# A change to a kernel

A Trainium2 kernel in raw Bass. Each change is traced through the code before it is run; then its result is given, and at the end why.

## The inputs

The reference program's inputs, by name, type and shape:

~~~text
x: float32 [4, 512, 512]
ctx_512: float32 [4, 1601, 128]
L0_attn_wq: float32 [512, 512]
L0_attn_wk: float32 [512, 256]
L0_attn_wv: float32 [512, 256]
L0_attn_wo: float32 [512, 512]
L0_xattn_Wq: float32 [512, 512]
L0_xattn_Wkv_expand: float32 [1024, 128]
L0_xattn_Wout: float32 [512, 512]
L0_ffn_weight1: bfloat16 [1408, 512]
L0_ffn_weight2: bfloat16 [1408, 512]
L0_ffn_weight3: bfloat16 [512, 1408]
~~~

## The kernel

This version passes the check below. Parts that the changes do not touch are left out, as marked.

~~~python
from contextlib import ExitStack
import concourse.bass as bass
from concourse import mybir
F32, F32R, BF16, I32 = mybir.dt.float32, mybir.dt.float32r, mybir.dt.bfloat16, mybir.dt.int32
ALU = mybir.AluOpType
ACT = mybir.ActivationFunctionType
AX = mybir.AxisListType
P = 128
B, S, D = 4, 512, 512
NH, HD = 16, 32
NP = NH // 2
KT = D // P
TT = S // P
# ... lines 14 to 26 left out
    def __init__(self, eng, sem, base=0):
        self.eng, self.sem, self.base, self.n = eng, sem, base, 0
# ... lines 29 to 36 left out
def crossed(b):
    return b >= B
def made(b, p):
# ... lines 40 to 43 left out
    return ({1: ["x0"], 2: ["x1"], 3: ["q0"], 4: ["k0"], 5: ["k1"], 6: ["q1"]} if crossed(b) else
            {2: ["q0"], 3: ["k0"], 4: ["q1"], 6: ["v0"]}).get(p, [])
NW, NB4, CB = 3, FF * D // 64, FF * D // 64 // P
WCOLS = NW * FF * KT
CW, PIECE = 352, 704
# ... lines 49 to 55 stand in the diff
    for b in range(1, NB):
        for p in range(NP):
# ... lines 58 to 61 left out
ROUND_STEPS = round_steps()
# ... lines 63 to 71 stand in the diff
def halved(b, p):
    if b == 0 and p < 2:
        return 1, p
    if p == NP - 1 and b + 2 < B:
# ... lines 76 to 83 left out
def values_of(b):
    return ["v0", "v1"] if crossed(b) else ["v0"]
def after(b, p, by):
    b, p = b + (p + by) // NP, (p + by) % NP
# ... lines 88 to 94 stand in the diff
            if after(b, p, 1):
                order.append(("rows", *after(b, p, 1)))
            if crossed(b) and p == 0:
                order += [("raw", b, what) for what in values_of(b)]
            order += [("exp", b, p, 2), ("exp", b, p, 3)]
            mid, end = rounds_of(b, p)
            if p == 1 and b > 0:
                order.append(("out", b - 1, 0))
                if mid is not None:
# ... lines 104 to 110 stand in the diff
            if end is not None:
                order.append(("round", end))
    return order + [("out", NB - 1, k) for k in range(2)]
def decoder_layer(nc, xs_dram, xt_dram, ctx_dram, w_self, w_cross, rope_dram, w_nat, w_t, nf_steps, nf_limits,
# ... lines 115 to 122 left out
    SB = 88
# ... lines 124 to 150 left out
    def pairs(b, p):
        return b * NP + p
# ... lines 153 to 158 left out
    with ctx:
        def sb(name, shape, dt):
            return ctx.enter_context(nc.sbuf_tensor(f"att_{name}", shape, dt))
        def sem(name):
            return ctx.enter_context(nc.semaphore(f"att_{name}"))
        cmask = nc.alloc_sbuf_tensor_at("att_cmask", [P, S], BF16, offset=(nc.sbuf_base + 31) // 32 * 32 + 4 * (2 * 1536 + 768))
        wh, wl = (sb(f"w_{n}", [P, KT, 1536], F32R) for n in ("hi", "lo"))
        xin = sb("x_in", [P, 2, S], F32)
        xh, xl = (sb(f"x_{n}", [P, KT, S], F32R) for n in ("hi", "lo"))
# ... lines 168 to 171 left out
        qh = sb("q_hi", [P, KT, S], F32R)
        ql = sb("q_lo", [P, KT, S], F32R)
        rsw = nc.alloc_sbuf_tensor_at("att_swapped", [P, 2, S], F32, offset=nc.sbuf_base + 8 * S)[:, :, :]
        kh = sb("k_hi", [P, KT, S], F32R)
        rsum = nc.alloc_sbuf_tensor_at("att_turned", [P, 2, S], F32, offset=nc.sbuf_base + 8 * S)[:, :, :]
        kl = sb("k_lo", [P, KT, S], F32R)
        vv = sb("v", [P, TT, 512], F32)
        w3_last = nc.alloc_sbuf_tensor_at("ffn_w3_last", [P, S], F32R, offset=nc.sbuf_base)
        raw = sb("raw", [P, 1024], F32)
# ... lines 181 to 188 left out
        pvr = sb("pv_raw", [P, 2, S], F32)
# ... lines 190 to 199 left out
        ident = sb("ident", [P, P], F32)
# ... lines 201 to 204 left out
        def part(of, at, width, dt=F32):
# ... lines 206 to 217 left out
        nat3 = [part(t, 0, 2816, BF16) for t in (vv[:, :, :].rearrange("p t c -> p (t c)"), zone)]
# ... lines 219 to 227 left out
        w0 = part(pt, 0, 3072).rearrange("p (k c) -> p k c", k=KT)
        wv0 = stage[:, :].rearrange("p (k c) -> p k c", k=KT)
# ... lines 230 to 239 left out
        PIECES_F = [((wh, wl)[w][:, i, 0:1024], E * w + 1024 * i, 1024, E * (w + 1)) for w, i in EARLY]
# ... lines 241 to 254 left out
        sco = ctx.enter_context(nc.psum_tensor("att_scores", [P, 2, 512], F32))
        stt = ctx.enter_context(nc.psum_tensor("att_scores_T", [P, 2, 1024], F32))
        pv = ctx.enter_context(nc.psum_tensor("att_pv", [P, 2, 512], F32))
        tab_in, const_ok, cst = sem("tab_in"), sem("const_ok"), sem("cst")
# ... lines 259 to 265 left out
        stk = [sem(f"stack_in{s}") for s in range(SLOTS)]
        mro = [sem(f"mrow_in{s}") for s in range(SLOTS)]
        sc_full, sc_free = sem("sc_full"), sem("sc_free")
        st_full, st_free = sem("st_full"), sem("st_free")
        out_free = sem("out_free")
        pv_half, pv_done, pv_free = sem("pv_half"), sem("pv_done"), sem("pv_free")
        o_over, o_div, o_hi, o_ok, res_in = sem("o_over_sums"), sem("o_divided"), sem("o_hi_ok"), sem("o_ok"), sem("res_in")
# ... lines 273 to 279 stand in the diff
        q1_swapped, q1_cos, q1_sin, q1_sum, max_free = (sem(n) for n in ("q1_swapped", "q1_cos", "q1_sin", "q1_sum", "max_free"))
        nat_in = [sem(f"nat_in{i}") for i in range(4)]
        scal_ok, tot_ok, rec_ok, scaln_ok, flat_out, sc_in = (sem(n) for n in (
            "scal_ok", "tot_ok", "rec_ok", "scaln_ok", "flat_out", "sc_in"))
        dq_ok, flatq_out, dqn_in, dqf_ok, rec_out, dq_out, nfc_in = (sem(n) for n in (
            "dq_ok", "flatq_out", "dqn_in", "dqf_ok", "rec_out", "dq_out", "nfc_in"))
        piece_in, piece_x = sem("piece_in"), sem("piece_x")
# ... lines 287 to 309 left out
        def wait_freed(eng, unit):
            by = {"out": out_free, "round": round_ok, "max": max_free, "first": first_in}
            eng.wait_ge(by[unit[0]] if unit[0] in by else st_free, FREED[unit])
# ... lines 313 to 323 left out
        def _(sp):
# ... lines 325 to 371 left out
            def store_round(u):
                r, at = u % 4, slice(CHUNK * (u // 4), CHUNK * (u // 4) + CHUNK)
# ... lines 374 to 377 left out
            def scaler_rows(i):
                lo, hi = ((0, FIRST_ROWS), (FIRST_ROWS, WCOLS // CHUNK))[i]
# ... lines 380 to 387 left out
            def load_residual(b, t):
                sp.wait_ge(y_out, 16 * b)
                if b == 0:
                    sp.wait_ge(scal_ok, 4)
# ... lines 392 to 394 left out
            for h in range(2):
# ... lines 396 to 405 stand in the diff
            for p in range(2, SLOTS):
                load_stacks(0, p)
            for w in range(2):
                sp.dma_start(nat12[:, w, :], w_nat[w]).then_inc(nat_in[2 + w], 16)
            sp.dma_start(nsteps[:, :], nf_steps).then_inc(nfc_in, 16)
            sp.dma_start(limits[:, :], nf_limits).then_inc(nfc_in, 16)
            for b in range(NB):
                for p in range(NP):
                    if (b, p) == (B - 1, 5):
                        store_round(SELF_ROUNDS - 1)
                        for done in piece_out:
                            sp.wait_ge(done, 8 * PIECES)
                    nxt = after(b, p, SLOTS - 1)
# ... lines 419 to 425 stand in the diff
                                         rec_t[:, P * w:P * w + P]).then_inc(rec_out, 16)
# ... lines 427 to 494 left out
        def _(pool):
# ... lines 496 to 506 left out
            pool.affine_select(out=ident[:, :], in_=ident[:, :], compare_op=ALU.not_equal, fill=1.0,
                               base=0, pattern=[[-1, P]], channel_multiplier=1).then_inc(const_ok, 1)
            pool.wait_ge(const_ok, 1)
            pool.memset(ones[:, :], 1.0).then_inc(const_ok, 1)
            pool.wait_ge(const_ok, 2)
            pool.memset(kst[96:97, 0, :, :].bitcast(F32), -1.0).then_inc(const_ok, 1)
# ... lines 513 to 521 stand in the diff
                pool.tensor_tensor(lo[:, g, :], rsum[:, j % 2, :], hi[:, g, :].bitcast(F32), ALU.subtract).then_inc(first_lo, 1)
            def lo_of_x(b, h):
                pool.wait_ge(x_hi, x_half(b, h))
                v = slice(2 * h, 2 * h + 2)
                pool.tensor_tensor(xl[:, v, :], xin[:, :, :], xh[:, v, :].bitcast(F32), ALU.subtract).then_inc(x_lo, 1)
# ... lines 527 to 530 left out
            def load_piece(i):
                if i == 0:
                    pool.wait_ge(rec_out, 16 * NW)
                else:
                    pool.wait_ge(piece_x, i)
                if i >= 2:
                    pool.wait_ge(piece_out[i % 2], 16 * (i // 2))
                at = slice(PIECE * i, PIECE * i + PIECE)
                pool.dma_start(xp[i % 2], w_t[:, at]).then_inc(piece_in, 16)
                for h in range(2):
                    pool.dma_start(recb[64 * h:64 * h + 64], rec_dram[h:h + 1, at].broadcast_to([64, PIECE])).then_inc(piece_in, 16)
            def divide(i):
                pool.wait_ge(piece_in, 48 * (i + 1))
                pool.tensor_tensor(xp[i % 2], xp[i % 2], recb, ALU.mult).then_inc(piece_x, 1)
            def store_piece(i):
                pool.wait_ge(piece_x, i + 1)
                pool.dma_start(x_nf[:, PIECE * i:PIECE * i + PIECE], xp[i % 2]).then_inc(piece_out[i % 2], 16)
            def split_turned(unit):
                b, what = unit[1:]
                hi, lo = (qh, ql) if what[0] == "q" else (kh, kl)
# ... lines 551 to 558 left out
            def rotate(unit):
# ... lines 560 to 565 left out
                pool.tensor_tensor(rsum, raw[:, :].rearrange("p (a c) -> p a c", a=2), cos, ALU.mult).then_inc(cosine, 1)
                pool.wait_ge(swapped, u + 1)
                pool.wait_ge(cosine, u + 1)
                pool.tensor_tensor(rsw, rsw, sin, ALU.mult).then_inc(sine, 1)
                pool.wait_ge(sine, u + 1)
# ... lines 571 to 578 stand in the diff
                    pool.wait_ge(o_ok, G)
                pool.tensor_tensor(pvr[:, 0, :], pvr[:, 0, :], turn[:, :], ALU.mult).then_inc(o_div, 1)
                pool.wait_ge(o_div, G + 1)
                pool.tensor_copy(oh[:, G % KT, :], pvr[:, 0, :]).then_inc(o_hi, 1)
                pool.wait_ge(o_hi, G + 1)
                pool.tensor_tensor(ol[:, G % KT, :], pvr[:, 0, :], oh[:, G % KT, :].bitcast(F32), ALU.subtract).then_inc(o_ok, 1)
# ... lines 585 to 594 stand in the diff
                lo_of_half(j)
# ... lines 596 to 598 left out
            pool.tensor_tensor(pvr[:, :, :], pvr[:, :, :], cos, ALU.mult).then_inc(q1_cos, 1)
# ... lines 600 to 607 left out
            def keep_causal(b, p, u):
                h, r = u // 2, u % 2
                at, every = 1536 * r + 1024 * h, (512, 384)[h]
# ... lines 611 to 616 left out
            def ffn_load(k):
                to, at, width, upto = PIECES_F[k]
# ... lines 619 to 625 left out
            def ffn_convert(k):
                to, at, width, upto = PIECES_F[k]
# ... lines 628 to 639 left out
            for b in range(NB):
                for p in range(NP):
                    if crossed(b):
                        keep_causal(b, p, 0)
# ... lines 644 to 650 stand in the diff
                            lo_of_weights(h, wl[:, 2 * h:2 * h + 2, 256:768], src, wh[:, 2 * h:2 * h + 2, 256:768])
# ... lines 652 to 656 left out
                    if (b, p) == (0, 0):
                        for h in range(2):
# ... lines 659 to 672 stand in the diff
                        pool.wait_ge(flatq_out, 16)
                        for w in range(NW):
                            pool.dma_start(by_row(dqn, w), flat_rows(flatq, w)).then_inc(dqn_in, 16)
                    if crossed(b + 1) and p in (1, 2):
                        nxt = (b + 1, 1) if p == 1 else (b + 2, 0)
                        pool.wait_ge(st_full, AT["raw", b + 1, f"x{p - 1}"] + 1)
# ... lines 679 to 699 left out
                    def turn_next():
                        if not crossed(b + 1):
                            for what in made(b + 1, p - 1):
                                if what[0] != "v":
                                    split_turned(("raw", b + 1, what))
                            for what in made(b + 1, p):
                                if what[0] != "v":
# ... lines 707 to 721 stand in the diff
                        pool.wait_ge(piece_out[0], 8 * PIECES)
# ... lines 723 to 735 left out
        def _(pe):
            T = nc.tensor
# ... lines 738 to 742 left out
            def products(out, a_hi, a_lo, b_hi, b_lo, start, stop):
                T.matmul(out, a_hi, b_hi, start=start, stop=False)
                T.matmul(out, a_hi, b_lo, start=False, stop=False)
                return T.matmul(out, a_lo, b_hi, start=False, stop=stop)
            def maxima(b, p, t):
                s = p % SLOTS
                if t == 0:
                    pe.wait_ge(stk[s], STK[b, p])
                n, each = unit_of(b, p, t), crossed(b) and (b, p, t) != (B, 0, 0)
                if n > 0 and not each:
                    pe.wait_ge(sc_free, n)
                width = max(256, P * (t + 1)) if crossed(b) else S
                for r in range(2):
                    if each:
                        pe.wait_ge(sc_free, n - 1 + r)
                    last = T.matmul(sco[:, r, 0:width], qst[0:96, s, r, P * t:P * t + P],
                                    kst[0:96, r if crossed(b) else 0, s, 0:width], start=True, stop=True)
                    if crossed(b) or r == 1:
                        last.then_inc(sc_full, 1)
            def first_maxima(t):
                if t == 0:
                    pe.wait_ge(stk[0], STK[0, 0])
                bank = bank_for(("max", t))
                for r in range(2):
# ... lines 767 to 772 stand in the diff
                    pe.wait_ge(max_free, TT)
                else:
                    pe.wait_ge(sc_free, unit_of(b, p, TT))
                T.transpose(bank[0:8, 0:P], mx[:, p % 2, :], ident[:, :]).then_inc(st_full, 1)
            def scores(b, p, u):
# ... lines 778 to 783 left out
                for i in range(2):
                    t = 2 * h + i
                    q0, at = ((0, 0), (128, 512), (256, 0), (256, 256))[t] if crossed(b) else (0, 512 * i)
# ... lines 787 to 789 left out
            def weigh(b, p, t):
                if t == 0:
                    if crossed(b):
# ... lines 793 to 799 stand in the diff
                    if crossed(b):
                        pe.wait_ge(kept, kept_of(b, p, 3))
                    wait_freed(pe, ("exp", b, p, 3))
                q0, at = halves_of(b)[t]
# ... lines 804 to 822 left out
            def wait_input(b, what):
                if crossed(b) and what[0] in "kv":
                    pe.wait_ge(c_split, b - B + 1)
                    if b == B:
                        pe.wait_ge(w_lo, 4)
                elif crossed(b):
                    pe.wait_ge(cut, CUT.index(("raw", b, "x1")) + 1)
                    if b == B:
                        pe.wait_ge(w_lo, 2)
                elif b > 0:
                    pe.wait_ge(x_lo, x_half(b, 1))
                else:
                    pe.wait_ge(x0_lo, 2)
# ... lines 836 to 843 stand in the diff
                bank = bank_for(unit) if i == 0 else stt[:, AT[unit] % 2, :]
                wait_input(b, what)
                kc = 1 if crossed(b) and k else KT
                for kt in range(kc):
                    s, c = (wk_at if k else wq_at)(b, kt, g0 + i)
                    a_hi, a_lo = (chi[:, :], clo[:, :]) if crossed(b) and k else (xh[:, kt, :], xl[:, kt, :])
                    last = products(bank[:, 512 * i:512 * i + 512], wh[:, s, c:c + P], wl[:, s, c:c + P],
                                    a_hi, a_lo, kt == 0, kt == kc - 1)
                if i == 1:
# ... lines 853 to 866 stand in the diff
                bank = bank_for(unit) if i == 0 else stt[:, AT[unit] % 2, :]
                wait_input(b, "v")
                n = 1 if crossed(b) else 2
                for j in range(n * i, n * i + n):
                    t = 2 * u + j
                    if crossed(b):
                        at = slice(512 * j, 512 * j + 512)
                        last = products(bank[:, at].rearrange("p (a c) -> p a c", a=2), chi[:, P * t:P * t + P], clo[:, P * t:P * t + P],
                                        wh[:, 0:2, 768:1024], wl[:, 0:2, 768:1024], True, True)
                    else:
                        for kt in range(KT):
                            last = products(bank[:, 256 * j:256 * j + 256], xh[:, kt, P * t:P * t + P], xl[:, kt, P * t:P * t + P],
# ... lines 879 to 884 stand in the diff
                    pe.wait_ge(w_lo, 6)
# ... lines 886 to 911 left out
            def make(b, whats, half):
                if not whats:
                    return
                what, i = (whats[half], (0, 1)) if len(whats) == 2 else (whats[0], (half,))
                for j in i:
                    if what[0] == "x":
                        turn_x(b, int(what[1]), j)
                    elif what[0] == "v":
# ... lines 920 to 937 stand in the diff
                    back, turn1, fore = (after(b, p, by) for by in (-1, 1, LEAD))
# ... lines 939 to 974 left out
                    if fore and (whats or p == 1):
                        maxima(*fore, 3)
                    if not ahead:
                        weigh(b, p, 0)
# ... lines 979 to 985 stand in the diff
                        pe.wait_ge(rec_ok, 1)
# ... lines 987 to 1000 left out
            def ffn_hidden(n, f):
                hi, lo = fx[n % 2]
# ... lines 1003 to 1063 left out
        @block.scalar
# ... lines 1065 to 1070 stand in the diff
                    u = int(what[1])
                    if crossed(b):
                        act.wait_ge(pv_done, pairs(b, 0))
                        A.activation(vv[:, 2 * u:2 * u + 2, :].rearrange("p a c -> p (a c)"), bank, ACT.Copy).then_inc(st_free, 1)
# ... lines 1075 to 1082 stand in the diff
                if what[0] == "x":
# ... lines 1084 to 1087 left out
                elif crossed(b):
                    hi, g0 = qh if what[0] == "q" else kh, 2 * int(what[1])
# ... lines 1090 to 1122 left out
            def copy_first(j):
                bank = wait_full(act, ("first", j // 2))
                if j >= 2:
                    act.wait_ge(first_read, j - 1)
                A.activation(raw[:, 512 * (j % 2):512 * (j % 2) + 512], bank[:, 512 * (j % 2):512 * (j % 2) + 512], ACT.Copy).then_inc(first_in, 1)
# ... lines 1128 to 1138 left out
            def copy_scalers(unit, to, width):
                bank = wait_full(act, unit)
                A.activation(to, bank[0:to.shape[0], 0:width], ACT.Copy).then_inc(st_free, 1)
            def exponential(b, p, u):
                bank = wait_full(act, ("exp", b, p, u))
                h, r = u // 2, u % 2
                if r == 0 and pairs(b, p) > 0:
                    act.wait_ge(pv_done if h else pv_half, pairs(b, p))
                if (b, p, u) == (B, 0, 1):
# ... lines 1148 to 1155 stand in the diff
                A.activation(probs_of(b, r)[:, 1024 * h:1024 * h + w], bank[:, 0:w], ACT.Exp, scale=SCALE).then_inc(st_free, 1)
            def copy_weighed(G):
                act.wait_ge(pv_done, 2 * G + 2)
                if G > 0:
                    act.wait_ge(o_ok, G)
                else:
                    act.wait_ge(first_lo, 5)
                A.activation(pvr[:, :, :], pv[:, :, :], ACT.Copy).then_inc(pv_free, 1)
            def hi_of_weights(out, whole):
                A.activation(out, whole, ACT.Copy).then_inc(w_hi, 1)
            for h in range(2):
                act.wait_ge(x0_in[h], 16)
# ... lines 1168 to 1176 stand in the diff
            load_rows(0, 0)
            evacuate(0, "v0")
            act.wait_ge(wo0_in, 16)
            for h in range(2):
                A.activation(wh[:, 2 * h:2 * h + 2, 1024:1536], wo0[:, 2 * h:2 * h + 2, :], ACT.Copy).then_inc(wo0_hi, 1)
            for b in range(NB):
                for p in range(NP):
                    turn1, (mid, end) = after(b, p, 1), rounds_of(b, p)
                    mine = scalar_passes(end) if end is not None else ()
# ... lines 1186 to 1215 left out
                    if (b, p) == (B, 6):
                        act.wait_ge(wo_in, 16)
                        for h in range(2):
                            k = slice(2 * h, 2 * h + 2)
# ... lines 1220 to 1226 stand in the diff
                        copy_scalers(("dq",), dq_t, NW * P)
            copy_weighed(pairs(NB, 0) // 2 - 1)
# ... lines 1229 to 1253 left out
        def _(dve):
# ... lines 1255 to 1263 left out
            def cut_raw(b, what):
# ... lines 1265 to 1274 left out
                hi, lo = (qh, ql) if what[0] == "q" else (kh, kl)
# ... lines 1276 to 1284 left out
            def turn_first(p):
                for what in made(1, p):
# ... lines 1287 to 1293 stand in the diff
                dve.wait_ge(tab_in, 16)
# ... lines 1295 to 1300 stand in the diff
                dve.wait_ge(first_read, j + 1)
                ch.tick(V.tensor_tensor(sm, sm, sw, ALU.add))
                ch.need()
                V.tensor_copy(hi[:, g, :], sm).then_inc(first_hi, 1)
            def first_maxima(t):
                bank = wait_full(dve, ("max", t))
                V.tensor_reduce(mx[:, 0, :].rearrange("p (r t) -> p r t", r=2)[:, :, t],
                                bank.rearrange("p (r c) -> p r c", r=2), AX.X, ALU.max).then_inc(max_free, 1)
            def maxima(b, p, t):
                if crossed(b):
                    width = P * (t + 1)
                    if (b, p, t) == (B, 0, 0):
                        dve.wait_ge(mask_ok, 1)
                    for r in range(2):
                        dve.wait_ge(sc_full, unit_of(b, p, t) + r + 1)
                        V.tensor_tensor_reduce(out=sco[:, r, 0:width], in0=sco[:, r, 0:width], in1=cmask[:, S - width:S],
                                               scale=1.0, scalar=NEG, op0=ALU.add, op1=ALU.max,
                                               accum_out=mx[:, p % 2, TT * r + t:TT * r + t + 1]).then_inc(sc_free, 1)
                    return
                dve.wait_ge(sc_full, unit_of(b, p, t) + 1)
                V.tensor_reduce(mx[:, p % 2, :].rearrange("p (r t) -> p r t", r=2)[:, :, t], sco[:, :, :],
                                AX.X, ALU.max).then_inc(sc_free, 1)
# ... lines 1323 to 1352 left out
            def end_spread(ts, rounds=2):
                lo, hi = ts[0], ts[-1] + 1
# ... lines 1355 to 1370 left out
            def largest(i, parts=1, part=0):
                dve.wait_ge(nat_in[i], 16)
                src = nat3[i] if i < 2 else nat12[:, i - 2, :]
                at, n = (2 * SB + SB // 2 * i, SB // 2) if i < 2 else (SB * (i - 2), SB)
                n //= parts
                last = V.tensor_reduce(scal[:, at + n * part:at + n * part + n],
                                       src[:, 64 * n * part:64 * n * part + 64 * n].rearrange("p (c k) -> p c k", k=64),
                                       AX.X, ALU.max, apply_absolute_value=True)
# ... lines 1379 to 1387 stand in the diff
                if not natural:
                    return v.rearrange("p (h f k) -> p h f k", h=2, f=FT)
                return v.rearrange("p (f k h) -> p h f k", h=2, f=FT) if w < 2 else v.rearrange("p (k f h) -> p h f k", h=2, f=FT)
            def rows_of_scalers():
                dve.wait_ge(scal_ok, 4)
# ... lines 1393 to 1395 left out
            def reciprocals():
                ch.tick(V.reciprocal(rec, scal))
                ch.need()
# ... lines 1399 to 1414 stand in the diff
                ch.tick(V.tensor_scalar(qf, ramax, 128.0, None, ALU.mult))
                ch.need()
                ch.tick(V.reciprocal(rqf, qf))
            def quantise_scalers():
                ch.need()
                ch.tick(V.tensor_tensor(six(qs), six(cen), qf[:, :, None].broadcast_to([SB, 6, 64]), ALU.mult))
                ch.need()
                dve.wait_ge(rec_out, 16 * NW)
                ch.tick(V.tensor_scalar(qr, qs, MAGIC, -MAGIC, ALU.add, ALU.add))
                ch.need()
                ch.tick(V.tensor_scalar(qr, qr, 127.0, -128.0, ALU.min, ALU.max))
                ch.need()
                ch.tick(V.tensor_tensor(six(dq), six(qr), rqf[:, :, None].broadcast_to([SB, 6, 64]), ALU.mult))
                ch.need()
                V.tensor_tensor(dq.rearrange("p (w x) -> p w x", w=NW), dq.rearrange("p (w x) -> p w x", w=NW), of_w, ALU.add).then_inc(dq_ok, 1)
            def order_dequantised():
                dve.wait_ge(dqn_in, 16 * NW)
                for w in range(NW):
                    V.tensor_copy(order_of(dqf, w, False), order_of(dqn, w, True)).then_inc(dqf_ok, 1)
            def exceed(u, k):
                x4, dqb = home(u)
                mine = [j for j in range(4) if j not in scalar_passes(u)]
# ... lines 1437 to 1449 left out
            def scale_rounded(u):
                bank = wait_full(dve, ("round", u))
                x4, dqb = home(u)
                base = NF4[0] + sum(STEP[4 * k + h] / 2 for k in scalar_passes(u) for h in range(4))
                dve.wait_ge(dqb_in, 16 * (u + 1))
# ... lines 1455 to 1476 stand in the diff
                for p in range(NP):
                    fore = after(b, p, LEAD)
                    G = pairs(b, p) // 2 - 1
# ... lines 1480 to 1500 left out
                        continue
# ... lines 1502 to 1507 stand in the diff
                        end_spread(range(TT))
# ... lines 1509 to 1511 left out
                        scale_rows(range(0, 2), TT - 1)
# ... lines 1513 to 1518 stand in the diff
                        end_spread(range(TT))
# ... lines 1520 to 1523 left out
                    if b > B and p == 5:
# ... lines 1525 to 1548 stand in the diff
                            cut_raw(b + 1, what)
                    early = bool(made(b + 1, p)) or p == 1
                    if fore and early:
                        maxima(*fore, 3)
# ... lines 1553 to 1561 stand in the diff
                        elif what[0] != "v" and b > 0:
                            swap(("raw", b + 1, what))
                    if crossed(b + 1) and b + 1 < NB and p == 3:
# ... lines 1565 to 1711 left out
        w_nat=np.stack([blocks(w1), blocks(w2), blocks3(w3)]),
# ... lines 1713 to 1729 left out
~~~

## The check

Each version is built for the chip and then run in the instruction-level simulator with its race detector on. The run must end, and the outputs must be finite and agree with the reference within bounds. A version can fail by a data race, a semaphore race, a deadlock, NaN or inf, wrong values, a read of memory that it has not written, or a refusal by the build. The simulator fills memory that was never written with NaN and refuses most reads of bytes that still belong to an earlier tile.

## Change 1, to the kernel above

~~~diff
--- before.py
+++ after.py
@@ -49,7 +49,7 @@
 CHUNK = 4 * CW
 PIECES, ROUNDS = WCOLS // PIECE, WCOLS // CHUNK * 4
 SELF_ROUNDS = 20
-FIRST_PIECE = 4
+PIECES_BY_STEP = [(0, 0, 0, 0, 0, 0, 1, 1), (1, 2, 1, 1, 0, 1, 1, 2), (1, 2, 1, 0, 0, 1, 1, 2), (1, 2, 1, 1, 0, 0, 0, 0)]
 FIRST_ROWS = 4
 def round_steps():
     steps = []
@@ -63,9 +63,12 @@
 def rounds_of(b, p):
     us = [u for u, step in enumerate(ROUND_STEPS) if step == (b, p)]
     return tuple((us if len(us) == 2 else [None] + us) + [None, None])[:2]
-def piece_of(b, p):
-    i = b * NP + p - FIRST_PIECE
-    return i if 0 <= i < PIECES else None
+def pieces_of(b, p):
+    if crossed(b):
+        return []
+    first = sum(sum(n) for n in PIECES_BY_STEP[:b]) + sum(PIECES_BY_STEP[b][:p])
+    return list(range(first, first + PIECES_BY_STEP[b][p]))
+assert pieces_of(B - 1, 3)[-1] == PIECES - 1
 def scalar_passes(u):
     b, p = ROUND_STEPS[u]
     return (0, 1, 3) if b < B - 1 and p in (3, 4) else (0,)
@@ -88,7 +91,7 @@
     return (b, p) if b < NB else None
 def ring_order():
     order = [("first", 0), ("first", 1), ("raw", 0, "q1")] + [("max", t) for t in range(TT)]
-    order += [("rows", 0, 0), ("raw", 0, "v0")]
+    order += [("rows", 0, 0)]
     for b in range(NB):
         for p in range(NP):
             order += [("exp", b, p, 0), ("exp", b, p, 1)]
@@ -104,7 +107,7 @@
                     order.append(("round", mid))
                 order.append(("out", b - 1, 1))
             order += [("raw", b + 1, what) for what in made(b + 1, p)]
-            if (b, p) == (0, 2):
+            if (b, p) == (0, 4):
                 order += [("sums",), ("rec",)]
             if (b, p) == (1, 0):
                 order.append(("dq",))
@@ -273,7 +276,7 @@
         ln_ok, y_out, seq = sem("ln_ok"), sem("y_out"), sem("seq")
         x0_in, x0_hi, x0_lo = [sem("x0_in0"), sem("x0_in1")], sem("x0_hi_ok"), sem("x0_lo_ok")
         w0_in = [sem(f"w0_in{kt}") for kt in range(KT)]
-        w0_hi, w0_lo, w0_lo2 = sem("w0_hi_ok"), sem("w0_lo_pool"), sem("w0_lo_vector")
+        w0_hi, w0_lo, v0_full, v0_free = (sem(n) for n in ("w0_hi_ok", "w0_lo_ok", "first_v_full", "first_v_free"))
         wv0_in, wv0_hi, wv0_lo, wo0_in, wo0_hi, wo0_lo = (sem(n) for n in (
             "wv0_in", "wv0_hi_ok", "wv0_lo_ok", "wo0_in", "wo0_hi_ok", "wo0_lo_ok"))
         first_in, first_read, first_hi, first_lo = (sem(n) for n in ("first_in", "first_read", "first_hi", "first_lo"))
@@ -396,10 +399,10 @@
                 sp.dma_start(x0[h], xt_dram[0, 2 * h:2 * h + 2].rearrange("k p s -> p k s")).then_inc(x0_in[h], 16)
             for kt in range(KT):
                 sp.dma_start(w0[:, kt, :], w_self[kt, :, 0:768]).then_inc(w0_in[kt], 16)
+            sp.dma_start(nat3[0], w_nat[2, :, 0:2816]).then_inc(nat_in[0], 16)
             sp.dma_start(rtab[:, :, :], rope_dram).then_inc(tab_in, 16)
             sp.dma_start(wv0, w_self[:, :, 768:1024].rearrange("k p c -> p k c")).then_inc(wv0_in, 16)
-            for h in range(2):
-                sp.dma_start(nat3[h], w_nat[2, :, 2816 * h:2816 * h + 2816]).then_inc(nat_in[h], 16)
+            sp.dma_start(nat3[1], w_nat[2, :, 2816:5632]).then_inc(nat_in[1], 16)
             for p in range(2):
                 load_stacks(0, p)
             sp.dma_start(wo0, w_self[:, :, 1024:1536].rearrange("k p c -> p k c")).then_inc(wo0_in, 16)
@@ -419,7 +422,7 @@
                     fresh = nxt and nxt[0] > b and nxt[1] == 0
                     if nxt and pairs(*nxt) >= SLOTS and not fresh:
                         load_stacks(*nxt)
-                    if (b, p) == (0, 3):
+                    if (b, p) == (0, 5):
                         sp.wait_ge(st_free, FREED["rec",])
                         for w in range(NW):
                             sp.dma_start(rec_dram[:, 5632 * w:5632 * w + 5632].rearrange("h (r c) -> h r c", c=P),
@@ -513,9 +516,6 @@
             pool.wait_ge(const_ok, 3)
             pool.memset(onesq, 1.0).then_inc(const_ok, 1)
             pool.wait_ge(const_ok, 4)
-            def lo_of_first_weights(kt):
-                pool.wait_ge(w0_hi, kt + 1)
-                pool.tensor_tensor(wl[:, kt, 0:768], w0[:, kt, :], wh[:, kt, 0:768].bitcast(F32), ALU.subtract).then_inc(w0_lo, 1)
             def lo_of_half(j):
                 hi, lo, g = ((kh, kl, 0), (qh, ql, 0), (qh, ql, 1), (kh, kl, 1))[j]
                 pool.wait_ge(first_hi, j + 1)
@@ -571,8 +571,8 @@
                 pool.tensor_tensor(rsum, rsum, rsw, ALU.add).then_inc(summed, 1)
             def weighed(G):
                 pool.wait_ge(o_over, G + 1)
-                if G == 0:
-                    pool.wait_ge(scal_ok, 4)
+                if G <= 1:
+                    pool.wait_ge(scal_ok, 2 + G)
                 elif G % KT == 0:
                     pool.wait_ge(st_full, AT["out", G // KT - 1, 1] + 1)
                 if G > 0:
@@ -585,10 +585,6 @@
             def lo_of_weights(i, out, whole, hi):
                 pool.wait_ge(w_hi, i + 1)
                 pool.tensor_tensor(out, whole, hi.bitcast(F32), ALU.subtract).then_inc(w_lo, 1)
-            for kt in (0, 2):
-                lo_of_first_weights(kt)
-            pool.wait_ge(wv0_hi, 1)
-            pool.tensor_tensor(wl[:, :, 768:1024], wv0, wh[:, :, 768:1024].bitcast(F32), ALU.subtract).then_inc(wv0_lo, 1)
             pool.wait_ge(x0_lo, 1)
             load_x(1, 0)
             for j in range(3):
@@ -644,7 +640,7 @@
                         keep_causal(b, p, 1)
                         keep_causal(b, p, 2)
                         keep_causal(b, p, 3)
-                    if p % 2 == 0 and pairs(b, p) > 0:
+                    if p % 2 == 0 and pairs(b, p) > 2 or (b, p) == (0, 3):
                         weighed(pairs(b, p) // 2 - 1)
                     if (b, p) == (B - 1, 1):
                         for h, src in enumerate((rsw, rsum)):
@@ -659,14 +655,14 @@
                             k = slice(2 * h, 2 * h + 2)
                             pool.wait_ge(wo0_hi, h + 1)
                             pool.tensor_tensor(wl[:, k, 1024:1536], wo0[:, k, :], wh[:, k, 1024:1536].bitcast(F32), ALU.subtract).then_inc(wo0_lo, 1)
-                    if (b, p) == (0, 2):
+                    if (b, p) == (0, 4):
                         pool.wait_ge(scaln_ok, NW)
                         for w in range(NW):
                             pool.dma_start(flat_rows(flat, w), by_row(scaln, w)).then_inc(flat_out, 16)
                         pool.wait_ge(flat_out, 16 * NW)
                         pool.dma_start(sc.rearrange("p (w x) -> p w x", w=NW),
                                        flat.rearrange("w (p x) -> p w x", p=SB)).then_inc(sc_in, 16)
-                    if (b, p) == (0, 6):
+                    if (b, p) == (0, 7):
                         pool.wait_ge(dq_ok, 1)
                         pool.dma_start(flatq.rearrange("w (p x) -> p w x", p=SB),
                                        dq.rearrange("p (w x) -> p w x", w=NW)).then_inc(flatq_out, 16)
@@ -707,15 +703,21 @@
                                     rotate(("raw", b + 1, what))
                     if b == 0:
                         turn_next()
-                    if piece_of(b, p) is not None:
-                        divide(piece_of(b, p))
-                        store_piece(piece_of(b, p))
-                    if (b, p) == (0, FIRST_PIECE - 1):
+                    if (b, p) == (0, 5):
                         pool.wait_ge(wo0_lo, 2)
-                    if after(b, p, 1) and piece_of(*after(b, p, 1)) is not None:
-                        load_piece(piece_of(*after(b, p, 1)))
+                        load_piece(0)
+                    mine = pieces_of(b, p)
+                    for i in mine[0:1]:
+                        divide(i)
+                        store_piece(i)
+                        if i + 1 < PIECES:
+                            load_piece(i + 1)
                     if b > 0:
                         turn_next()
+                    for i in mine[1:2]:
+                        divide(i)
+                        store_piece(i)
+                        load_piece(i + 1)
                     if (b, p) == (B - 1, 2):
                         lo_of_weights(2, wl[:, :, 0:P], rtab[:, 0, :].rearrange("p (g c) -> p g c", g=KT), wh[:, :, 0:P])
                         lo_of_weights(3, wl[:, 0:2, 768:1024], rtab[:, 1, :].rearrange("p (g c) -> p g c", g=2), wh[:, 0:2, 768:1024])
@@ -767,6 +769,7 @@
                     last = T.matmul(bank[:, 512 * r:512 * r + 512], qst[0:96, 0, r, P * t:P * t + P],
                                     kst[0:96, 0, 0, :], start=True, stop=True)
                 last.then_inc(st_full, 1)
+            WARM = 16
             def turn_maxima(b, p):
                 bank = bank_for(("rows", b, p))
                 if (b, p) == (0, 0):
@@ -793,7 +796,10 @@
                         pe.wait_ge(kept, kept_of(b, p, 1))
                     wait_freed(pe, ("exp", b, p, 1))
                     if p == 0:
-                        wait_freed(pe, ("raw", b, values_of(b)[-1]))
+                        if b == 0:
+                            pe.wait_ge(v0_free, 1)
+                        else:
+                            wait_freed(pe, ("raw", b, values_of(b)[-1]))
                     if p % 2 == 0 and pairs(b, p) > 0:
                         pe.wait_ge(pv_free, pairs(b, p) // 2)
                 if t == 2:
@@ -836,8 +842,7 @@
                     if what[0] == "v":
                         pe.wait_ge(wv0_lo, 1)
                     else:
-                        pe.wait_ge(w0_lo, 2)
-                        pe.wait_ge(w0_lo2, 2)
+                        pe.wait_ge(w0_lo, KT)
             def project(b, what, i):
                 unit = ("raw", b, what)
                 g0, k = 2 * int(what[1]), what[0] == "k"
@@ -853,14 +858,19 @@
                     last.then_inc(st_full, 1)
             def project_first(j):
                 bank = bank_for(("first", j))
+                of = lambda kt: [(bank[:, 512 * i:512 * i + 512], *at(0, kt, j)) for i, at in enumerate((wk_at, wq_at) if j == 0 else (wq_at, wk_at))]
                 for kt in range(KT):
                     if j == 0:
                         pe.wait_ge(x0_lo, kt // 2 + 1)
-                        pe.wait_ge(w0_lo2 if kt % 2 else w0_lo, kt // 2 + 1)
-                    for i, at in enumerate((wk_at, wq_at) if j == 0 else (wq_at, wk_at)):
-                        s, c = at(0, kt, j)
-                        last = products(bank[:, 512 * i:512 * i + 512], wh[:, s, c:c + P], wl[:, s, c:c + P],
-                                        xh[:, kt, :], xl[:, kt, :], kt == 0, kt == KT - 1)
+                        pe.wait_ge(w0_hi, kt + 1)
+                    for out, s, c in of(kt):
+                        for x in (xh, xl):
+                            T.matmul(out, wh[:, s, c:c + P], x[:, kt, :], start=kt == 0 and x is xh, stop=False)
+                for kt in range(KT):
+                    if j == 0:
+                        pe.wait_ge(w0_lo, kt + 1)
+                    for out, s, c in of(kt):
+                        last = T.matmul(out, wl[:, s, c:c + P], xh[:, kt, :], start=False, stop=kt == KT - 1)
                 last.then_inc(st_full, 1)
             def project_values(b, u, i):
                 unit = ("raw", b, f"v{u}")
@@ -879,6 +889,13 @@
                                             wh[:, kt, 768:1024], wl[:, kt, 768:1024], kt == 0, kt == KT - 1)
                 if i == 1:
                     last.then_inc(st_full, 1)
+            def first_value(t):
+                wait_input(0, "v")
+                for kt in range(KT):
+                    last = products(pv[:, t // 2, 256 * (t % 2):256 * (t % 2) + 256], xh[:, kt, P * t:P * t + P], xl[:, kt, P * t:P * t + P],
+                                    wh[:, kt, 768:1024], wl[:, kt, 768:1024], kt == 0, kt == KT - 1)
+                if t == TT - 1:
+                    last.then_inc(v0_full, 1)
             def project_out(b, k):
                 bank = bank_for(("out", b, k))
                 if b == B:
@@ -920,18 +937,25 @@
                         project_values(b, int(what[1]), j)
                     else:
                         project(b, what, j)
+            pe.wait_ge(const_ok, 1)
+            for i in range(WARM):
+                T.matmul(sco[:, i % 2, 0:P], ident[:, :], ident[:, :], start=True, stop=True)
             for j in range(2):
                 project_first(j)
             for half in range(2):
                 make(0, ["q1"], half)
+            first_value(0)
             pe.wait_ge(const_ok, CONSTS)
-            for t in range(TT):
-                first_maxima(t)
+            first_maxima(0)
+            first_maxima(1)
+            first_value(1)
+            first_maxima(2)
+            first_maxima(3)
+            first_value(2)
             turn_maxima(0, 0)
-            for t in range(2):
-                maxima(0, 1, t)
-                make(0, ["v0"], t)
-            for t in range(2, TT):
+            maxima(0, 1, 0)
+            first_value(3)
+            for t in range(1, TT):
                 maxima(0, 1, t)
             for b in range(NB):
                 for p in range(NP):
@@ -979,7 +1003,7 @@
                         weigh(b, p, 1)
                     if end is not None:
                         rounding(end)
-                    if (b, p) == (0, 2):
+                    if (b, p) == (0, 4):
                         bank = bank_for(("sums",))
                         pe.wait_ge(tot_ok, 1)
                         T.matmul(bank[:, 0:NW], onesq, tot, start=True, stop=True).then_inc(st_full, 1)
@@ -1065,6 +1089,11 @@
         def _(act):
             A = nc.scalar
             def evacuate(b, what):
+                if (b, what) == (0, "v0"):
+                    act.wait_ge(v0_full, 1)
+                    act.wait_ge(scal_ok, 1)
+                    A.activation(vv[:, :, 0:256], pv[:, :, :].rearrange("p a (t c) -> p (a t) c", t=2), ACT.Copy).then_inc(v0_free, 1)
+                    return
                 unit = ("raw", b, what)
                 bank = wait_full(act, unit)
                 if what[0] == "v":
@@ -1075,8 +1104,6 @@
                     else:
                         if b > 1:
                             act.wait_ge(pv_done, pairs(b - 1, 0))
-                        if b == 0:
-                            act.wait_ge(scal_ok, 1)
                         at = 256 * (b % 2)
                         A.activation(vv[:, :, at:at + 256], bank.rearrange("p (t c) -> p t c", t=TT), ACT.Copy).then_inc(st_free, 1)
                     return
@@ -1148,8 +1175,7 @@
                     act.wait_ge(pv_done, pairs(b, p))
                 if (b, p, u) == (0, 0, 0):
                     act.wait_ge(x0_lo, 2)
-                    act.wait_ge(w0_lo, 2)
-                    act.wait_ge(w0_lo2, 2)
+                    act.wait_ge(w0_lo, KT)
                 if (b, p, u) == (0, 0, 3):
                     act.wait_ge(q1_sum, 1)
                 w = (896, 512)[h] if crossed(b) else 1024
@@ -1168,9 +1194,11 @@
                 A.activation(xh[:, 2 * h:2 * h + 2, :], x0[h], ACT.Copy).then_inc(x0_hi, 1)
             for kt in range(KT):
                 hi_of_first_weights(kt)
+            for j in range(2):
+                copy_first(j)
             act.wait_ge(wv0_in, 16)
             A.activation(wh[:, :, 768:1024], wv0, ACT.Copy).then_inc(wv0_hi, 1)
-            for j in range(4):
+            for j in range(2, 4):
                 copy_first(j)
             evacuate(0, "q1")
             copy_rows(0, 0)
@@ -1220,7 +1248,7 @@
                             hi_of_weights(wh[:, k, 1024:1536], y[:, k, :])
                     for what in made(b + 1, p):
                         evacuate(b + 1, what)
-                    if (b, p) == (0, 2):
+                    if (b, p) == (0, 4):
                         copy_scalers(("sums",), sumf, NW)
                         copy_scalers(("rec",), rec_t, NW * P)
                     if (b, p) == (1, 0):
@@ -1287,7 +1315,9 @@
                     if what[0] != "v":
                         swap(("raw", 1, what))
             def rotate_half(j):
-                hi, g = ((kh, 0), (qh, 0), (qh, 1), (kh, 1))[j]
+                begin_half(j)
+                end_half(j)
+            def begin_half(j):
                 r, sw, sm = (t[:, j % 2, :] for t in (raw[:, :].rearrange("p (a c) -> p a c", a=2), rsw, rsum))
                 dve.wait_ge(first_in, j + 1)
                 ch.tick(V.stream_shuffle(sw, r, [i ^ 2 for i in range(32)]))
@@ -1295,6 +1325,9 @@
                 if j >= 2:
                     dve.wait_ge(first_lo, j - 1)
                 V.tensor_tensor(sm, r, rtab[:, 0, :], ALU.mult).then_inc(first_read, 1)
+            def end_half(j):
+                hi, g = ((kh, 0), (qh, 0), (qh, 1), (kh, 1))[j]
+                sw, sm = (t[:, j % 2, :] for t in (rsw, rsum))
                 ch.need()
                 ch.tick(V.tensor_tensor(sw, sw, rtab[:, 1, :], ALU.mult))
                 ch.need()
@@ -1379,9 +1412,9 @@
                 if part == parts - 1:
                     last.then_inc(scal_ok, 1)
             def largest_behind(b, p, t):
-                n = TT * pairs(b, p) + t
-                if n < 10:
-                    i, parts, part = (1, 2, n) if n < 2 else (2 + (n - 2) // 4, 4, (n - 2) % 4)
+                n = TT * (p - 2) + t
+                if b == 0 and 0 <= n < 10:
+                    i, parts, part = (2 + n // 4, 4, n % 4) if n < 8 else (1, 2, n - 8)
                     largest(i, parts, part)
             def order_of(t, w, natural):
                 v = t[:, SB * w:SB * w + SB]
@@ -1399,16 +1432,18 @@
                 V.tensor_scalar(rec, rec, 3.0e38, None, ALU.min).then_inc(rec_ok, 1)
             six = lambda t: t.rearrange("p (s k) -> p s k", k=64)
             of_w = meanf[0:SB, :, None].broadcast_to([SB, NW, P])
-            def centre_scalers():
+            def mean_of_scalers():
                 dve.wait_ge(st_free, FREED["sums",])
                 ch.tick(V.tensor_scalar(mean[:, 0:NW], sumf, 1.0 / NB4, None, ALU.mult))
                 ch.need()
                 ch.tick(V.tensor_copy(meanf, mean[:, 0:NW]))
+            def centre_scalers():
                 ch.need()
                 dve.wait_ge(sc_in, 16)
                 ch.tick(V.tensor_tensor(cen.rearrange("p (w x) -> p w x", w=NW), sc.rearrange("p (w x) -> p w x", w=NW), of_w, ALU.subtract))
                 ch.need()
                 ch.tick(V.tensor_reduce(amax, six(cen), AX.X, ALU.max, apply_absolute_value=True))
+            def scales_of_scalers():
                 ch.need()
                 ch.tick(V.reciprocal(ramax, amax))
                 ch.need()
@@ -1455,22 +1490,26 @@
                 if u > 0:
                     dve.wait_ge(w_out, 64 * u)
                 V.scalar_tensor_tensor(wout, bank[:, 0:CW], base, dqb, ALU.add, ALU.mult).then_inc(round_ok, 1)
-            for h in range(2):
+            def lo_of_first_x(h):
                 dve.wait_ge(x0_hi, h + 1)
                 V.tensor_tensor(xl[:, 2 * h:2 * h + 2, :], x0[h], xh[:, 2 * h:2 * h + 2, :].bitcast(F32), ALU.subtract).then_inc(x0_lo, 1)
-            for kt in (1, 3):
+            def lo_of_first_weights(kt):
                 dve.wait_ge(w0_hi, kt + 1)
-                V.tensor_tensor(wl[:, kt, 0:768], w0[:, kt, :], wh[:, kt, 0:768].bitcast(F32), ALU.subtract).then_inc(w0_lo2, 1)
+                V.tensor_tensor(wl[:, kt, 0:768], w0[:, kt, :], wh[:, kt, 0:768].bitcast(F32), ALU.subtract).then_inc(w0_lo, 1)
+            for h in range(2):
+                lo_of_first_x(h)
+            for kt in range(KT):
+                lo_of_first_weights(kt)
             largest(0)
-            for j in range(3):
+            for j in range(2):
                 rotate_half(j)
+            dve.wait_ge(wv0_hi, 1)
+            V.tensor_tensor(wl[:, :, 768:1024], wv0, wh[:, :, 768:1024].bitcast(F32), ALU.subtract).then_inc(wv0_lo, 1)
+            rotate_half(2)
             wait_freed(dve, ("raw", 0, "q1"))
             V.stream_shuffle(qsw, pvr[:, :, :], [i ^ 2 for i in range(32)]).then_inc(q1_swapped, 1)
             for t in range(TT):
                 first_maxima(t)
-            rotate_half(3)
-            dve.wait_ge(q1_sum, 1)
-            V.tensor_copy(qh[:, 2:4, :], pvr[:, :, :]).then_inc(first_hi, 1)
             for t in range(TT):
                 maxima(0, 1, t)
             for b in range(NB):
@@ -1502,6 +1541,8 @@
                     if fore:
                         maxima(*fore, 0)
                         largest_behind(b, p, 0)
+                    if (b, p) == (0, 0):
+                        begin_half(3)
                     if b == 0 and p > 0:
                         turn_first(p - 1)
                     if b > 0 and not late(b) and p == 2:
@@ -1513,6 +1554,8 @@
                     if fore:
                         maxima(*fore, 1)
                         largest_behind(b, p, 1)
+                    if (b, p) == (0, 0):
+                        end_half(3)
                     if b > 0 and not late(b) and p == 2:
                         scale_rows(range(TT), TT - 1)
                     if late(b) and p == 3:
@@ -1525,24 +1568,21 @@
                         scale_rows(range(2, TT), TT - 1)
                     if p % 2 == 0 and pairs(b, p) > 0:
                         sums_of(G)
-                    if (b, p) == (0, 2):
+                    if (b, p) == (0, 4):
                         rows_of_scalers()
-                    if (b, p) == (0, 4):
-                        centre_scalers()
-                    if (b, p) == (0, 6):
-                        quantise_scalers()
-                    if (b, p) == (1, 0):
-                        order_dequantised()
                     beside = 0 < b < B - 1 and p == 6
                     if not beside:
                         exceeds(end, (1, 2))
                     if fore:
                         maxima(*fore, 2)
                         largest_behind(b, p, 2)
+                    if (b, p) == (0, 0):
+                        dve.wait_ge(q1_sum, 1)
+                        V.tensor_copy(qh[:, 2:4, :], pvr[:, :, :]).then_inc(first_hi, 1)
                     exceeds(end, (1, 2, 3) if beside else (3,))
                     if p % 2 == 0 and pairs(b, p) > 0:
                         over_sums(G)
-                    if (b, p) == (0, 2):
+                    if (b, p) == (0, 4):
                         reciprocals()
                     if crossed(b + 1):
                         for what in made(b + 1, p)[:-1]:
@@ -1553,9 +1593,17 @@
                         largest_behind(b, p, 3)
                     if end is not None:
                         scale_rounded(end)
+                    if (b, p) == (1, 0):
+                        order_dequantised()
                     if fore and not early:
                         maxima(*fore, 3)
                         largest_behind(b, p, 3)
+                    if (b, p) == (0, 5):
+                        mean_of_scalers()
+                        centre_scalers()
+                    if (b, p) == (0, 6):
+                        scales_of_scalers()
+                        quantise_scalers()
                     for what in made(b + 1, p)[-1:]:
                         if crossed(b + 1):
                             cut_raw(b + 1, what)
~~~

### Trace

1. The diff, in order.
 - `PIECES_BY_STEP`/`pieces_of` replace `FIRST_PIECE`/`piece_of`.
 - The stt ring loses `("raw", 0, "v0")`; `sums`/`rec` move from (0,2) to (0,4).
 - Semaphores: `w0_lo2` goes, `v0_full` and `v0_free` come.
 - SP: `nat3[0]` loads earlier; the `rec` store moves from (0,3) to (0,5).
 - Pool: the first-weight and `wv0` low parts leave; `weighed(0)` moves to (0,3) and waits `scal_ok` 2+G; the scaler DMAs move to (0,4) and (0,7); the piece loop is new.
 - PE: 16 warm matmuls into `sco`, `project_first` in two passes, `first_value` into `pv`.
 - ACT: v0 is evacuated from `pv`; two `copy_first` calls precede the `wv0` copy.
 - DVE: takes the low parts, splits `rotate_half(3)`, reorders `largest`, moves the scaler stages.

2. Pieces. `w_nat` has 5632 columns, so FF = 1408, WCOLS = 16896 and PIECES = 24. The table rows sum to 2, 9, 8, 5: 24. `pieces_of(3, 3)` starts at 19 + 4 = 23, so the assertion holds. First trip: (0,5) runs `load_piece(0)` after `rec_out` 48; (0,6) divides 0, stores it and loads 1. Middle: (1,1) has pieces 3 and 4; the first slice loads 4, the second divides it and loads 5. Last: 23 loads nothing, by `if i + 1 < PIECES`. The second slice has no guard, but its last piece is 21 at (3,1).
 Does single `recb` get overwritten early? `pool.wait_ge(piece_x, i)` holds the load until the previous divide is complete. Piece 2 waits `piece_out[0]` 16. Each `piece_out` ends at 12·16 = 192 = 8·PIECES, matching the SP wait.

3. First projection. `pe.wait_ge(x0_lo, kt // 2 + 1)` follows DVE reading `xh`, so both x parts exist; `w0_hi` kt+1 covers `wh`; `w0_lo` kt+1 covers `wl`. Each output is its own 512-column bank with one start (kt 0, `xh`) and one stop. The three products are the same set as before. DVE alone increments `w0_lo`, in order, to 4, and the exponential that overwrites `w0` in `pt` waits for KT = 4.

4. Warm matmuls. `ident` is complete at `const_ok` 1, the affine select's increment. Pool waits between the printed later increments. The first readers of `sco` wait `sc_full`, after PE has rewritten it with `start=True`. The Trainium skill's PSUM page says matmuls complete in program order.

5. v0 in `pv`. Each bank holds two 256-column groups. Does the second group's start damage the first? The PSUM page says `first_mm` clears bits, not data, and group t has finished before t+1 begins. ACT waits `v0_full`; `weigh(0, 0, 0)` waits `v0_free` before writing `pv` and reading `vv`. The rearrange gives [128, 4, 256] on both sides, and `scal_ok` 1 (`largest(0)`) protects `nat3[0]` in `vv`. `wv0_lo` comes from DVE after halves 0 and 1, which need only `project_first(0)` and ACT copies placed before the `wv0` work. No cycle.

6. Ring. Parities become first0 0, first1 1, q1 0, max 1,0,1,0, rows 1, exp 0. PE issues these units in that order. The changed lines replace v0's `wait_freed` and `wait_full`.

7. Half 3 postponed: is there a deadlock? DVE at (0,0) does `maxima(0, 2, 0)` before `begin_half(3)` (the prologue handles pair 1, so LEAD looks like 2). Pair 2 then needs its stack. K is 256 wide and a non-crossed pair uses one k head for both r, which points to eight k heads, four per group: k group 1 first matters at pair 4. q group 1 is half 2, finished in the prologue. `q1` also serves pairs from 4. The body of `load_stacks` is left out, so the mapping is inferred. `first_hi` still rises 4 then 5, and Pool computes `q1_cos` after `for j in range(3)`, so `q1_sum` does not appear to need half 3.
 In `end_half`, `ch.need()` and `first_read` 4 order the sum after both inputs. `raw` is reused by evacuations at (0,2) after exp(0,2), whose rows need DVE's `maxima(0, 2, 3)`, later in DVE order than `begin_half(3)`.

8. `largest_behind`: n is 0–3 at (0,2), 4–7 at (0,3), 8–9 at (0,4). Sources run 2, 3, 1, with parts 0–3, 0–3, 0–1. So `scal_ok` is 2 after (0,2), 3 after (0,3), 4 in (0,4). `weighed(0)` needs 2, `weighed(1)` needs 3. Each `nat12` half is 11264 bytes; if `oh` and `ol` lie under it consecutively, `ol[:, 0]` ends at 10240 in the first half and `ol[:, 1]` ends at 12288 in the second, which fits 2+G. The layout is left out.
 `nat3[1]` in `zone` now lives until (0,4); what else uses `zone` is left out. `load_residual` for b = 0 waits `scal_ok` 4, and its position in SP is left out: too early a place could stall SP.

9. Scaler chain. DVE (0,4): `rows_of_scalers`, `over_sums(1)`, `reciprocals`; `weighed(1)` on Pool needs `o_over` 2 and then Pool issues the DMAs. PE's sums follow `maxima(*fore, 3)`, while DVE's reciprocals precede its matching maxima; neither needs the other's later work. ACT copies `rec`, SP stores it at (0,5). DVE (0,5) waits `sc_in` from Pool (0,4); DVE (0,6) waits `rec_out`; Pool (0,7) waits `dq_ok`. Each wait looks backwards.

10. `order_dequantised` now follows `scale_rounded` in (1,0). If (1,0) held a round, it would wait for `dqb_in` fed by that very dequantisation. SELF_ROUNDS is 20 and the last is stored at (3,5); steps (1,1) to (3,4) number exactly 20, which suggests (1,0) is empty. The round list itself is left out.

11. Pool's lost `wv0_hi` wait: Pool still waits `first_hi` 3, incremented by DVE after its `wv0` subtraction in the same strict FIFO, so later Pool work stays behind that read of `stage`.

12. Weighing: no printed line fails. The riskiest new access is `first_value` in `pv`, closed by `pe.wait_ge(v0_free, 1)`. Remaining doubt lies in the unseen placement of `zone` and of the residual load; a deadlock there would be the likeliest failure. The forecast is a pass.

Verdict before the run: it passes the check (chance of passing: 75 in 100).

### Result

The version passed the check. It also gave the right result on a Trainium2 chip.

## Why change 1 passed

A near version deadlocked:

~~~text
DeadlockException: Deadlock detected!
simulate(): machine quiescent with 13 timeline(s) still parked — deadlock:
  Core 0: PE waits for DVE, DVE waits for PE.
  Core 0: PE is stuck at I-3308 (EventSemaphore, just before kernel.py:927): att_dqf_ok (Sem186) is 0 and must be >= 3. DVE I-11389 (TensorCopy, kernel.py:1468) would add 1, but comes 1 instruction after I-11387, where DVE is stuck; 2 more instructions would add to it.
  Core 0: DVE is stuck at I-11387 (TensorReduce, kernel.py:1354): att_sc_full (Sem130) is 39 and must be >= 40. PE I-3314 (Matmult, kernel.py:760) would add 1, but comes 5 instructions after I-3308, where PE is stuck; 340 more instructions would add to it.
[cut]
~~~

From that version to this one:

~~~diff
--- before.py
+++ after.py
@@ -1594,4 +1594,6 @@
                     if end is not None:
                         scale_rounded(end)
+                    if (b, p) == (1, 0):
+                        order_dequantised()
                     if fore and not early:
                         maxima(*fore, 3)
@@ -1603,6 +1605,4 @@
                         scales_of_scalers()
                         quantise_scalers()
-                    if (b, p) == (1, 0):
-                        order_dequantised()
                     for what in made(b + 1, p)[-1:]:
                         if crossed(b + 1):
~~~

The riskiest move is `order_dequantised()`, shifted within step (1, 0) past `maxima(*fore, 2)`. There `made(2, 0)` is empty and p is 0, so `early` is false. DVE's fourth maxima therefore sits under `if fore and not early`, and PE likewise skips its early `maxima(*fore, 3)`. PE's wait for `dqf_ok` comes before its late matmuls for that tile.

The new place, after `scale_rounded(end)` and before `if fore and not early`, lets DVE's three `tensor_copy` increments precede its wait for those matmuls. Its earlier maxima depend on matmuls PE has already issued.

The near version put the call after the late maxima. Its message is the resulting cycle. PE sits at I-3308 with `att_dqf_ok` 0 of 3. The first copy, I-11389, stands behind DVE's I-11387, which needs `att_sc_full` 40 and has 39. The fortieth comes from PE's I-3314, five instructions behind I-3308. With fore (1, 2), pair 10, and the prologue starting at pair 1, 9·4 + 3 + 1 = 40.

The rule is from the code and the message: each engine follows its own order, so work that releases PE must precede DVE's wait for PE's later work. The earlier kernel was protected by its call before `maxima(*fore, 2)`.

The trace in hindsight. No step decided the real risk. Step 10 looked at the moved `order_dequantised` only against rounds, and step 9 ended its chain before PE's wait for `dqf_ok`; the ordering against `maxima(*fore, 3)` was never tested.

Step 5 is false in "which need only `project_first(0)` and ACT copies": the printed `dve.wait_ge(tab_in, 16)` is a further need, harmless here because SP loads that table without it depending on `wv0`.

Steps 7, 8 and 10 leaned on left-out stack loading, layout and round list. The pass settles the doubts about the residual load and `zone` for this run.

To carry over. When a stage that releases one engine is moved later within another engine's loop step, check each wait it now follows, including conditional ones such as `if fore and not early`: none may need work that the first engine issues after the wait being released.
